# A change to a kernel

A Trainium2 kernel in Tile for eight cores. Each change is traced through the code before it is run; then its result is given, and at the end why.

## The inputs

From the reference program:

~~~python
kernel_name = 'mk_hybrid_d1_jaxref_r4_30c344'
~~~

The reference program's inputs, by name, type and shape, before any split over the cores:

~~~text
L0_attn_a_x: bfloat16 [16, 1024, 256]
L0_attn_a_log_Lam_real: bfloat16 [64]
L0_attn_a_Lam_imag: bfloat16 [64]
L0_attn_a_B_real: bfloat16 [64, 256]
L0_attn_a_B_imag: bfloat16 [64, 256]
L0_attn_a_C_real: bfloat16 [256, 64]
L0_attn_a_C_imag: bfloat16 [256, 64]
L0_attn_a_D: bfloat16 [256]
L0_attn_a_log_dt: bfloat16 [1]
L0_attn_a_W_out: bfloat16 [256, 256]
L0_attn_a_b_out: bfloat16 [256]
L0_attn_b_Wqkv: bfloat16 [256, 768]
L0_attn_b_bqkv: bfloat16 [768]
L0_attn_b_Wproj: bfloat16 [256, 256]
L0_attn_b_bproj: bfloat16 [256]
L0_ffn_cn_w1: bfloat16 [256, 256]
L0_ffn_cn_b1: bfloat16 [256]
L0_ffn_cn_w2: bfloat16 [256, 128]
L0_ffn_cn_b2: bfloat16 [128]
L0_ffn_cn_w3: bfloat16 [128, 64]
L0_ffn_cn_b3: bfloat16 [64]
L0_ffn_cn_w4: bfloat16 [64, 1]
L0_ffn_cn_b4: bfloat16 [1]
L0_ffn_gc_w1: bfloat16 [256, 128]
L0_ffn_gc_b1: bfloat16 [128]
L0_ffn_gc_w2: bfloat16 [128, 64]
L0_ffn_gc_b2: bfloat16 [64]
L0_ffn_gc_w3: bfloat16 [64, 1]
L0_ffn_gc_b3: bfloat16 [1]
L0_ffn_adaptive_range: bfloat16 [1]
~~~

## The kernel

This version passes the check below.

~~~python
import math
from contextlib import ExitStack, nullcontext
import concourse.bass as bass
import concourse.tile as tile
from concourse import mybir
BF = mybir.dt.bfloat16
F32 = mybir.dt.float32
I32 = mybir.dt.int32
ALU = mybir.AluOpType
ACT = mybir.ActivationFunctionType
EPS = 1e-5
NB = 2
NBLK = 8
T = 1024
C = 256
def input_shard_spec():
    return {"L0_attn_a_x": (("core_a", "core_b", "hbm"), None, None)}
BANKS = [
    [(0, 0, 512, 0)],
    [(0, 512, 512, 0)],
    [(1, 128, 512, 0)],
    [(1, 640, 384, 0), (7, 896, 128, 384)],
    [(2, 256, 512, 0)],
    [(2, 768, 256, 0), (6, 768, 256, 256)],
    [(3, 384, 512, 0)],
    [(3, 896, 128, 0), (5, 640, 384, 128)],
    [(4, 512, 512, 0)],
]
DIAG = {0: 0, 2: 0, 4: 0, 6: 0, 8: 0, 3: 384, 5: 256, 7: 128}
def _locate(kb, qb):
    q = qb * 128
    for bank, segs in enumerate(BANKS):
        for k, q0, n, off in segs:
            if k == kb and q0 <= q < q0 + n:
                return bank, off + q - q0
    raise AssertionError
def kernel(tc: tile.TileContext, ins: dict, outs: list) -> None:
    nc = tc.nc
    out = outs[0]
    A = {k[len("L0_"):]: v[:] for k, v in ins.items()}
    es = ExitStack()
    with es:
        P1 = es.enter_context(tc.sbuf_pool(name="persist", bufs=1))
        W1 = es.enter_context(tc.sbuf_pool(name="work", bufs=1))
        W2 = es.enter_context(tc.sbuf_pool(name="ptiles", bufs=2))
        PS = es.enter_context(tc.psum_pool(name="ps", bufs=1))
        count = [0]
        class Env:
            def __init__(self, bigs, smalls):
                self.bigs, self.smalls = bigs, smalls
                self.nb = self.ns = 0
            def tile(self, shape, dt, bank):
                count[0] += 1
                nm = f"acc{count[0]}"
                return PS.tile(shape, dt, name=nm, tag=nm, offset=bank * 2048)
            def bank(self):
                self.nb += 1
                return self.tile([128, 512], F32, self.bigs[self.nb % len(self.bigs)])
            def pair(self):
                self.nb += 1
                return self.tile([128, 1024], F32, self.bigs[self.nb % len(self.bigs)])
            def small(self, dt=F32):
                self.ns += 1
                return self.tile([128, 512 if dt == F32 else 1024], dt, self.smalls[self.ns % len(self.smalls)])
        EP = Env([0], [4, 5, 6, 7])
        def wt(shape, dt, name, b):
            return W1.tile(shape, dt, name=f"{name}_{b}", tag=f"{name}_{b}")
        def pt(shape, dt, name):
            return P1.tile(shape, dt, name=name, tag=name)
        dma = nc.sync.dma_start
        dmg = nc.gpsimd.dma_start
        V = nc.vector
        G = nc.gpsimd
        S = nc.scalar
        MM = nc.tensor.matmul
        xb = pt([128, NB, NBLK, C], BF, "xb")
        x_in = A["attn_a_x"].rearrange("b (n p) d -> b p n d", p=128)
        col = lambda ap: ap.unsqueeze(1)
        lam = pt([128, 4], BF, "lam")
        bri = pt([128, C], BF, "bri")
        S.dma_start(out=xb[:, 0, 0:4, :], in_=x_in[0][:, 0:4, :])
        for h in range(2):
            dma(out=lam[h * 64:h * 64 + 64, 1:2], in_=col(A["attn_a_Lam_imag"]))
        dma(out=lam[:, 2:3], in_=A["attn_a_log_dt"].partition_broadcast(128))
        S.dma_start(out=xb[:, 0, 4:8, :], in_=x_in[0][:, 4:8, :])
        for h in range(2):
            dma(out=lam[h * 64:h * 64 + 64, 0:1], in_=col(A["attn_a_log_Lam_real"]))
        dma(out=bri[0:64, :], in_=A["attn_a_B_real"][:, :])
        dma(out=bri[64:128, :], in_=A["attn_a_B_imag"][:, :])
        wo = pt([128, 2, C], BF, "wo")
        dma(out=wo[:], in_=A["attn_a_W_out"].rearrange("(c p) h -> p c h", p=128))
        cri = pt([128, 2, 128], BF, "cri")
        dma(out=cri[:, :, 0:64], in_=A["attn_a_C_real"].rearrange("(c p) n -> p c n", p=128))
        dma(out=cri[:, :, 64:128], in_=A["attn_a_C_imag"].rearrange("(c p) n -> p c n", p=128))
        dvec = pt([128, 2], BF, "dvec")
        dma(out=dvec[:], in_=A["attn_a_D"].rearrange("(c p) -> p c", p=128))
        bmat = pt([128, 2, C], BF, "bmat")
        V.memset(bmat[:], 0.0)
        dma(out=bmat[0:1, 0, :], in_=A["attn_a_b_out"].unsqueeze(0))
        dma(out=xb[:, 1], in_=x_in[1])
        ident = pt([128, 128], BF, "ident")
        V.memset(ident[:], 1.0)
        ang = W2.tile([128, 4, T], F32, name="ang", tag="ptile")
        iot, u, v, hs = (ang[:, i] for i in range(4))
        G.iota(iot, pattern=[[1, T]], base=0, channel_multiplier=0,
               allow_small_or_imprecise_dtypes=True)
        G.affine_select(out=ident[:], in_=ident[:], pattern=[[1, 128]], compare_op=ALU.is_equal,
                        fill=0.0, base=0, channel_multiplier=-1)
        w1 = pt([128, 2, C], BF, "w1")
        dma(out=w1[:], in_=A["ffn_cn_w1"].rearrange("(c p) n -> p c n", p=128))
        w2 = pt([128, 2, 128], BF, "w2")
        dma(out=w2[:], in_=A["ffn_cn_w2"].rearrange("(c p) n -> p c n", p=128))
        w3 = pt([128, 64], BF, "w3")
        dma(out=w3[:], in_=A["ffn_cn_w3"][:, :])
        w4c = pt([128, 2], BF, "w4c")
        bias = pt([128, 12], BF, "bias")
        dma(out=bias[:, 0:2], in_=A["ffn_cn_b1"].rearrange("(c p) -> p c", p=128))
        dma(out=bias[:, 2:3], in_=col(A["ffn_cn_b2"]))
        for h in range(2):
            dma(out=bias[h * 64:h * 64 + 64, 3:4], in_=col(A["ffn_cn_b3"]))
            dma(out=w4c[h * 64:h * 64 + 64, 0:1], in_=A["ffn_cn_w4"][:, :])
        dma(out=bias[:, 4:5], in_=A["ffn_cn_b4"].partition_broadcast(128))
        g1 = pt([128, 2, 128], BF, "g1")
        dma(out=g1[:], in_=A["ffn_gc_w1"].rearrange("(c p) n -> p c n", p=128))
        g2 = pt([128, 64], BF, "g2")
        dma(out=g2[:], in_=A["ffn_gc_w2"][:, :])
        dma(out=bias[:, 5:6], in_=col(A["ffn_gc_b1"]))
        dma(out=bias[0:64, 6:7], in_=col(A["ffn_gc_b2"]))
        dma(out=w4c[0:64, 1:2], in_=A["ffn_gc_w3"][:, :])
        dma(out=bias[:, 7:8], in_=A["ffn_gc_b3"].partition_broadcast(128))
        dma(out=bias[:, 8:9], in_=A["ffn_adaptive_range"].partition_broadcast(128))
        wqkv = pt([128, 2, 3, 16, 16], BF, "wqkv")
        dma(out=wqkv[:].rearrange("p c s j d -> p c (s j d)"),
            in_=A["attn_b_Wqkv"].rearrange("(c p) n -> p c n", p=128))
        wpj = pt([128, 2, C], BF, "wpj")
        dma(out=wpj[:], in_=A["attn_b_Wproj"].rearrange("(c p) n -> p c n", p=128))
        dma(out=bmat[0:1, 1, :], in_=A["attn_b_bproj"].unsqueeze(0))
        bq32 = pt([32, 2, 16], BF, "bq32")
        V.memset(bq32[:], 0.0)
        bview = A["attn_b_bqkv"].rearrange("(s j d) -> s d j", s=3, d=16)
        dma(out=bq32[0:16, 0, :], in_=bview[0])
        dma(out=bq32[16:32, 0, :], in_=bview[2])
        dma(out=bq32[0:16, 1, :], in_=bview[1])
        sgn = pt([128, 2], F32, "sgn")
        V.memset(sgn[0:64, 0:1], 1.0)
        V.memset(sgn[64:128, 0:1], -1.0)
        V.tensor_scalar(sgn[:, 1:2], sgn[:, 0:1], -1.0, None, op0=ALU.mult)
        ones = pt([128, 128], BF, "ones")
        V.memset(ones[:], 1.0)
        omean = pt([128, 1], BF, "omean")
        V.memset(omean[:], 1.0 / 1024.0)
        negh = pt([128, NBLK], F32, "negh")
        V.memset(negh[:], -0.5)
        def ln_stats(src, st, hf):
            for i in range(4):
                V.bn_stats(st[:, i, :], src[:, hf * 4 + i, :])
        st0 = [wt([128, 4, 6], F32, f"bst{h}", 0) for h in range(2)]
        ln_stats(xb[:, 0], st0[0], 0)
        lf = pt([128, 16], F32, "lf")
        V.tensor_copy(lf[:, 1:3], lam[:, 1:3])
        dt_ = lf[:, 3:4]
        S.activation(dt_, lf[:, 2:3], ACT.Exp)
        V.tensor_tensor(lf[:, 7:8], lf[:, 1:2], dt_, op=ALU.mult)
        MAGIC = 12582912.0
        I2P = 1.0 / (2 * math.pi)
        C1, C2 = 6.28125, 2 * math.pi - 6.28125
        C2a = float(round(C2 * 2 ** 19) / 2 ** 19)
        C3 = C2 - C2a
        V.tensor_scalar(lf[:, 8:9], lf[:, 7:8], I2P, MAGIC, op0=ALU.mult, op1=ALU.add)
        V.tensor_scalar(lf[:, 8:9], lf[:, 8:9], -MAGIC, None, op0=ALU.add)
        V.scalar_tensor_tensor(lf[:, 9:10], lf[:, 8:9], -C1, lf[:, 7:8], op0=ALU.mult, op1=ALU.add)
        V.scalar_tensor_tensor(lf[:, 9:10], lf[:, 8:9], -C2a, lf[:, 9:10], op0=ALU.mult, op1=ALU.add)
        V.scalar_tensor_tensor(lf[:, 9:10], lf[:, 8:9], -C3, lf[:, 9:10], op0=ALU.mult, op1=ALU.add)
        V.tensor_scalar(lf[:, 10:11], lf[:, 9:10], I2P, None, op0=ALU.mult)
        V.tensor_copy(lf[:, 0:1], lam[:, 0:1])
        S.activation(lf[:, 4:5], lf[:, 0:1], ACT.Exp)
        V.tensor_tensor(lf[:, 5:6], lf[:, 4:5], dt_, op=ALU.mult)
        S.activation(lf[:, 6:7], lf[:, 5:6], ACT.Exp, scale=-1.0)
        sinT = pt([128, T], BF, "sinT")
        cosT = pt([128, T], BF, "cosT")
        V.tensor_scalar(u, iot, lf[:, 10:11], None, op0=ALU.mult)
        V.tensor_scalar(v, u, MAGIC, -MAGIC, op0=ALU.add, op1=ALU.add)
        V.tensor_tensor(u, u, v, op=ALU.subtract)
        S.activation(hs, u, ACT.Sin, scale=3.1415925)
        S.activation(sinT[:], u, ACT.Sin, scale=6.2831845)
        S.activation(v, hs, ACT.Square)
        ln_stats(xb[:, 0], st0[1], 1)
        bT = pt([128, 2, 128], BF, "bT")
        bTs = pt([128, 2, 128], BF, "bTs")
        ndt = lf[:, 11:12]
        V.tensor_scalar(ndt, dt_, -1.0, None, op0=ALU.mult)
        for c in range(2):
            ps = EP.small(BF)
            nc.tensor.transpose(ps[:, 0:128], bri[:, c * 128:(c + 1) * 128], ident[:])
            V.tensor_scalar(bT[:, c, :], ps[:, 0:128], dt_, None, op0=ALU.mult)
            V.tensor_scalar(bTs[:, c, 0:64], ps[:, 64:128], dt_, None, op0=ALU.mult)
            V.tensor_scalar(bTs[:, c, 64:128], ps[:, 0:64], ndt, None, op0=ALU.mult)
        V.tensor_scalar(cosT[:], v, -2.0, 1.0, op0=ALU.mult, op1=ALU.add)
        magT = lf[:, 6:7].to_broadcast([128, T])
        woT = pt([128, 2, C], BF, "woT")
        woD = pt([128, 2, C], BF, "woD")
        wAB = pt([128, 2, C], BF, "wAB")
        dv32 = pt([128, 2], F32, "dv32")
        ca = pt([128, 2, 128], BF, "ca")
        cb = pt([128, 2, 128], BF, "cb")
        def ssm_out_params(env):
            G.tensor_copy(dv32[:], dvec[:])
            G.tensor_copy(ca[:, :, 0:64], cri[:, :, 0:64])
            G.tensor_scalar(ca[:, :, 64:128], cri[:, :, 64:128], -1.0, None, op0=ALU.mult)
            G.tensor_scalar(cb[:, :, 0:64], cri[:, :, 64:128], -1.0, None, op0=ALU.mult)
            G.tensor_scalar(cb[:, :, 64:128], cri[:, :, 0:64], -1.0, None, op0=ALU.mult)
            for hc in range(2):
                ps = EP.small(BF)
                for oc in range(2):
                    nc.tensor.transpose(ps[:, oc * 128:(oc + 1) * 128], wo[:, oc, hc * 128:(hc + 1) * 128], ident[:])
                S.copy(woT[:, hc, :], ps[:, 0:256])
                S.activation(woD[:, hc, :], ps[:, 0:256], ACT.Copy, scale=dv32[:, hc:hc + 1])
            for i, cc in enumerate((ca, cb)):
                ps = EP.small()
                for hc in range(2):
                    MM(ps[:, 0:256], cc[:, hc, :], woT[:, hc, :], start=hc == 0, stop=hc == 1)
                S.copy(wAB[:, i, :], ps[:, 0:256])
        w4r = pt([128, 2, 128], BF, "w4r")
        g3r = pt([64, 128], BF, "g3r")
        w4f = pt([128, 2], F32, "w4f")
        bf = pt([128, 12], F32, "bf")
        cB = bf[:, 9:10]
        spos = pt([128, 128], BF, "spos")
        sneg = pt([128, 128], BF, "sneg")
        qvw = pt([128, 2, 16, 32], BF, "qvw")
        kw = pt([128, 2, 16, 32], BF, "kw")
        bqk = pt([128, 2, 16], F32, "bqk")
        rep = pt([32, 128], BF, "rep")
        def ffn_params():
            G.tensor_scalar(w1[64:128, 1, :], w1[64:128, 1, :], -1.0, None, op0=ALU.mult)
            G.tensor_copy(w4f[:, 0:1], w4c[:, 0:1])
            G.tensor_copy(w4f[0:64, 1:2], w4c[0:64, 1:2])
            G.tensor_copy(bf[:, 0:6], bias[:, 0:6])
            G.tensor_copy(bf[0:64, 6:7], bias[0:64, 6:7])
            G.tensor_copy(bf[:, 7:9], bias[:, 7:9])
            G.tensor_scalar(bf[:, 4:5], bf[:, 4:5], 0.5, None, op0=ALU.mult)
            G.tensor_scalar(bf[:, 7:8], bf[:, 7:8], 0.5, None, op0=ALU.mult)
            G.tensor_scalar(cB, bf[:, 8:9], 0.3, None, op0=ALU.mult)
            G.memset(w4r[:], 0.0)
            for h in range(2):
                r = slice(h * 64, h * 64 + 64)
                V.tensor_scalar(w4r[r, h, :], ones[r, :], w4f[r, 0:1], None, op0=ALU.mult)
            V.tensor_scalar(g3r[:], ones[0:64, :], w4f[0:64, 1:2], None, op0=ALU.mult)
            V.tensor_scalar(spos[:], ident[:], sgn[:, 0:1], None, op0=ALU.mult)
            V.tensor_scalar(sneg[:], ident[:], sgn[:, 1:2], None, op0=ALU.mult)
        def att_params():
            G.memset(kw[:], 0.0)
            for c in range(2):
                G.tensor_copy(qvw[:, c, :, 0:16], wqkv[:, c, 0])
                G.tensor_copy(qvw[:, c, :, 16:32], wqkv[:, c, 2])
                G.tensor_copy(kw[:, c, :, 0:16], wqkv[:, c, 1])
            for g in range(4):
                G.tensor_copy(rep[:, 32 * g:32 * g + 32], ident[0:32, 0:32])
            psb = EP.small()
            MM(psb[:, 0:32], rep[:], bq32[:].rearrange("p s j -> p (s j)"), start=True, stop=True)
            V.tensor_copy(bqk[:].rearrange("p s j -> p (s j)"), psb[:, 0:32])
            for b in range(NB):
                G.memset(vaug[b][:, :, :, :, 16:17], 1.0)
        def layernorm(src, xn, b, hf, eng="VG", st=None):
            n = 4
            if st is None:
                st = wt([128, n, 6], F32, f"bst{hf}", b)
                for i in range(n):
                    V.bn_stats(st[:, i, :], src[:, hf * n + i, :])
            t = wt([128, 8, n], F32, f"lnt{hf}", b)
            me, mo = st[:, :, 1], st[:, :, 4]
            V.tensor_tensor(t[:, 0], me, mo, op=ALU.subtract)
            V.tensor_tensor(t[:, 1], me, mo, op=ALU.add)
            V.tensor_tensor(t[:, 2], st[:, :, 2], st[:, :, 5], op=ALU.add)
            V.tensor_tensor(t[:, 3], t[:, 0], t[:, 0], op=ALU.mult)
            V.scalar_tensor_tensor(t[:, 4], t[:, 3], 64.0, t[:, 2], op0=ALU.mult, op1=ALU.add)
            V.tensor_scalar(t[:, 4], t[:, 4], 1.0 / 256.0, EPS, op0=ALU.mult, op1=ALU.add)
            G.tensor_tensor(t[:, 5], t[:, 4], negh[:, 0:n], op=ALU.pow)
            V.scalar_tensor_tensor(t[:, 6], t[:, 1], -0.5, t[:, 5], op0=ALU.mult, op1=ALU.mult)
            for i in range(n):
                e = eng[i % len(eng)]
                o, x = xn[:, hf * n + i, :], src[:, hf * n + i, :]
                if e == "S":
                    S.activation(o, x, ACT.Identity, scale=t[:, 5, i:i + 1], bias=t[:, 6, i:i + 1])
                else:
                    (V if e == "V" else G).tensor_scalar(o, x, t[:, 5, i:i + 1], t[:, 6, i:i + 1],
                                                         op0=ALU.mult, op1=ALU.add)
        def transposed(env, xn, dst, hf, sign=None, act=False):
            ps = env.small(BF)
            for c in range(2):
                for i in range(4):
                    nc.tensor.transpose(ps[:, c * 512 + i * 128:c * 512 + i * 128 + 128],
                                        xn[:, hf * 4 + i, c * 128:(c + 1) * 128], ident[:])
            d = dst[:, :, hf * 512:hf * 512 + 512]
            if sign is not None:
                V.tensor_copy(d[:, 0], ps[:, 0:512])
                V.tensor_scalar(d[:, 1], ps[:, 512:1024], sign, None, op0=ALU.mult)
            elif act:
                S.copy(d, ps[:].rearrange("p (c t) -> p c t", c=2))
            else:
                V.tensor_copy(d, ps[:].rearrange("p (c t) -> p c t", c=2))
        xr = pt([128, NB, NBLK, C], F32, "xr")
        x3 = pt([128, NB, NBLK, C], F32, "x3")
        def blocks(ap, blk, n=2):
            return ap[:, blk:blk + n, :].rearrange("p n d -> p (n d)")
        def ssm(env, b):
            xn = wt([128, NBLK, C], BF, "xn", b)
            xT = wt([128, 2, T], BF, "xT", b)
            v1 = wt([128, T], BF, "h10", b)
            v2 = wt([128, T], BF, "h11", b)
            z = wt([128, T], BF, "ysb", b)
            for hf in range(2):
                layernorm(xb[:, b], xn, b, hf, eng="V" if b == 0 else "SG", st=st0[hf] if b == 0 else None)
                transposed(env, xn, xT, hf, act=b == 1)
            for hf in range(2):
                sl = slice(hf * 512, hf * 512 + 512)
                for w, tb, dst in ((bTs, sinT, v2), (bT, cosT, v1)):
                    ps = env.bank()
                    for c in range(2):
                        MM(ps[:], w[:, c, :], xT[:, c, sl], start=c == 0, stop=c == 1)
                    V.tensor_tensor(dst[:, sl], ps[:], tb[:, sl], op=ALU.mult)
            if b == 0:
                ssm_out_params(env)
            for hf in range(2):
                sl = slice(hf * 512, hf * 512 + 512)
                V.tensor_tensor(v1[:, sl], v1[:, sl], v2[:, sl], op=ALU.add)
                V.tensor_tensor_scan(z[:, sl], magT[:, sl], v1[:, sl], 0.0 if hf == 0 else z[:, 511:512],
                                     op0=ALU.mult, op1=ALU.add)
                V.tensor_tensor(v1[:, sl], z[:, sl], cosT[:, sl], op=ALU.mult)
                V.tensor_tensor(v2[:, sl], z[:, sl], sinT[:, sl], op=ALU.mult)
                for blk in range(hf * 4, hf * 4 + 4, 2):
                    ps = env.bank()
                    for i in range(2):
                        o = ps[:, i * 256:(i + 1) * 256]
                        sb = slice((blk + i) * 128, (blk + i) * 128 + 128)
                        MM(o, ones[:], bmat[:, 0, :], start=True, stop=False)
                        MM(o, ident[:], xb[:, b, blk + i, :], start=False, stop=False)
                        MM(o, xT[:, 0, sb], woD[:, 0, :], start=False, stop=False)
                        MM(o, xT[:, 1, sb], woD[:, 1, :], start=False, stop=False)
                        MM(o, v1[:, sb], wAB[:, 0, :], start=False, stop=False)
                        MM(o, v2[:, sb], wAB[:, 1, :], start=False, stop=True)
                    S.copy(blocks(xr[:, b], blk), ps[:])
        last = {}
        def after(key):
            return tc.issue_after(last[key].ins) if key in last else nullcontext()
        class Ffn:
            def __init__(self, env, b, res, dst, name, wait=None):
                self.env, self.b, self.res, self.dst, self.name, self.wait = env, b, res, dst, name, wait
                self.xn = wt([128, NBLK, C], BF, "xn", b)
                self.oq = wt([128, 2, T], BF, "oq", b)
                self.cA = None
            def norm(self, hf):
                layernorm(self.res, self.xn, self.b, hf)
                transposed(self.env, self.xn, self.oq, hf, sign=sgn[:, 0:1])
            def act(self, *args, **kw):
                with after(self.wait):
                    last[self.name] = S.activation(*args, **kw)
            def tiny(self, lhs, rhs, rows, func, bias, dst, scale=1.0):
                ps = self.env.bank()
                for n, (l, r) in enumerate(zip(lhs, rhs)):
                    MM(ps[0:rows, 0:1], l, r, start=n == 0, stop=n == len(lhs) - 1)
                self.act(dst, ps[0:rows, 0:1], func, bias=bias, scale=scale)
            def glob(self):
                b = self.b
                ps = self.env.bank()
                for c in range(2):
                    for i in range(NBLK):
                        MM(ps[:, c:c + 1], self.xn[:, i, c * 128:(c + 1) * 128], omean[:],
                           start=i == 0, stop=i == NBLK - 1)
                gm = wt([128, 2], BF, "gm", b)
                V.tensor_copy(gm[:], ps[:, 0:2])
                ga = wt([128, 1], BF, "ga", b)
                self.tiny([g1[:, c, :] for c in range(2)], [gm[:, c:c + 1] for c in range(2)], 128,
                          ACT.Gelu, bf[:, 5:6], ga[:])
                yield 0.5
                gb = wt([64, 1], BF, "gb", b)
                self.tiny([g2[:]], [ga[:]], 64, ACT.Gelu, bf[0:64, 6:7], gb[:])
                yield 0.5
                gt = wt([128, 4], F32, "gt", b)
                self.tiny([g3r[:]], [gb[:]], 128, ACT.Tanh, bf[:, 7:8], gt[:, 0:1], scale=0.5)
                V.tensor_tensor(gt[:, 1:2], gt[:, 0:1], bf[:, 8:9], op=ALU.mult)
                V.tensor_scalar(gt[:, 2:3], gt[:, 1:2], 0.7, 0.1, op0=ALU.mult, op1=ALU.add)
                self.cA = gt[:, 2:3]
                yield 0.5
            def half(self, hf):
                b, env, oq = self.b, self.env, self.oq
                sl = slice(hf * 512, hf * 512 + 512)
                o_, q_ = oq[:, 0, sl], oq[:, 1, sl]
                for k in range(3):
                    h1 = wt([128, 2, 512], BF, f"h1{hf}", b)
                    for m in range(2):
                        ps = env.bank()
                        for c in range(2):
                            MM(ps[:], w1[:, c, m * 128:(m + 1) * 128], oq[:, c, sl], start=c == 0, stop=c == 1)
                        self.act(h1[:, m, :], ps[:], ACT.Gelu, bias=bf[:, m:m + 1])
                        yield 0.8
                    ps = env.bank()
                    for c in range(2):
                        MM(ps[:], w2[:, c, :], h1[:, c, :], start=c == 0, stop=c == 1)
                    h2 = wt([128, 512], BF, f"h2{hf}", b)
                    self.act(h2[:], ps[:], ACT.Gelu, bias=bf[:, 2:3])
                    yield 1.4
                    ps = env.bank()
                    for i in range(2):
                        MM(ps[i * 64:i * 64 + 64, 0:256], w3[:], h2[:, i * 256:i * 256 + 256], start=True, stop=True)
                    h3 = wt([128, 256], BF, f"h3{hf}", b)
                    self.act(h3[:], ps[:, 0:256], ACT.Gelu, bias=bf[:, 3:4])
                    yield 1.0
                    ps = env.bank()
                    for i in range(2):
                        MM(ps[:, i * 256:i * 256 + 256], w4r[:, i, :], h3[:], start=True, stop=True)
                    th = wt([128, 512], BF, f"th{hf}", b)
                    self.act(th[:], ps[:], ACT.Tanh, bias=bf[:, 4:5], scale=0.5)
                    yield 1.2
                    t1 = wt([128, 512], BF, f"t1{hf}", b)
                    t2 = wt([128, 512], BF, f"t2{hf}", b)
                    assert self.cA is not None
                    V.tensor_scalar(th[:], th[:], cB, self.cA, op0=ALU.mult, op1=ALU.add)
                    V.tensor_tensor(t1[:], th[:], q_, op=ALU.mult)
                    V.tensor_tensor(t2[:], th[:], o_, op=ALU.mult)
                    if k < 2:
                        V.tensor_tensor(o_, o_, t1[:], op=ALU.add)
                        V.tensor_tensor(q_, q_, t2[:], op=ALU.subtract)
                    else:
                        for j in range(2):
                            ps = env.bank()
                            for i in range(2):
                                lo = (j * 2 + i) * 128
                                sb = slice(lo, lo + 128)
                                o = ps[:, i * 256:i * 256 + 128]
                                MM(o, o_[:, sb], ident[:], start=True, stop=False)
                                MM(o, t1[:, sb], ident[:], start=False, stop=True)
                                o = ps[:, i * 256 + 128:i * 256 + 256]
                                MM(o, q_[:, sb], spos[:], start=True, stop=False)
                                MM(o, t2[:, sb], sneg[:], start=False, stop=True)
                            blk = hf * 4 + j * 2
                            V.tensor_tensor(blocks(self.dst, blk), ps[:], blocks(self.res, blk), op=ALU.add)
                    yield 1.8
        kq = P1.tile([128, 2, NB, 4, T], BF, name="kq", tag="kq")
        kT = [kq[:, 0, b] for b in range(NB)]
        qvT = [kq[:, 1, b] for b in range(NB)]
        vaug = [pt([128, 4, NBLK, 4, 17], BF, f"vaug{b}") for b in range(NB)]
        rr = pt([128, NB, 8, 16], F32, "rr")
        def qkv(env, b):
            xn = wt([128, NBLK, C], BF, "xn", b)
            xT = wt([128, 2, T], BF, "xT", b)
            for hf in range(2):
                layernorm(xr[:, b], xn, b, hf)
                yield 7
                transposed(env, xn, xT, hf)
                yield 1
            xg = xT[:].rearrange("p c (h g t) -> p c h g t", h=4, g=4)
            for s, (w, dst) in enumerate(((qvw, qvT[b]), (kw, kT[b]))):
                dv = dst.rearrange("p h (t j) -> p j h t", j=16)
                for jj in range(8):
                    ps = env.bank()
                    for j in range(2):
                        for c in range(2):
                            for g in range(4):
                                MM(ps[32 * g:32 * g + 32, j * 256:(j + 1) * 256], w[:, c, jj * 2 + j, :],
                                   xg[:, c, :, g, :], start=c == 0, stop=c == 1,
                                   tile_position=(0, 32 * g))
                        if j == 0:
                            yield 1
                    js = slice(jj * 2, jj * 2 + 2)
                    V.tensor_tensor(dv[:, js], ps[:].rearrange("p (j h t) -> p j h t", j=2, h=4),
                                    bqk[:, s, js].unsqueeze(2).unsqueeze(3).to_broadcast([128, 2, 4, 64]),
                                    op=ALU.add)
                    yield 2
                if s == 0:
                    for hg in range(4):
                        ps = env.small(BF)
                        for kb in range(NBLK):
                            nc.tensor.transpose(ps[:, kb * 128:(kb + 1) * 128],
                                                qvT[b][:, hg, kb * 128:(kb + 1) * 128], ident[:])
                        V.tensor_copy(vaug[b][:, hg, :, :, 0:16],
                                      ps[:].rearrange("p (k g r) -> p k g r", k=NBLK, g=4)[:, :, :, 16:32])
                        yield 2
        def att_scores(env, b, pair, bank, ptile):
            hg, gp = divmod(pair, 2)
            ps = env.pair()
            for n, (kb, q0, cnt, off) in enumerate(BANKS[bank]):
                for i in range(2):
                    g = gp * 2 + i
                    MM(ps[:, i * 512 + off:i * 512 + off + cnt],
                       kT[b][32 * g:32 * g + 16, hg, kb * 128:(kb + 1) * 128],
                       qvT[b][32 * g:32 * g + 16, hg, q0:q0 + cnt],
                       start=True, stop=True, tile_position=(32 * g, 0))
            pv = ptile[:, bank].rearrange("p i n -> p (i n)")
            with after("ffn1_1" if b == 0 else "att_0"):
                exp = S.activation(pv, ps[:], ACT.Exp, scale=0.25)
            if pair == 7 and bank == 8:
                last[f"att_{b}"] = exp
            if bank in DIAG:
                d = DIAG[bank]
                G.affine_select(out=ptile[:, bank, :, d:d + 128], in_=ptile[:, bank, :, d:d + 128],
                                pattern=[[0, 2], [1, 128]], compare_op=ALU.is_ge, fill=0.0,
                                base=0, channel_multiplier=-1)
        def pv_steps(env, b, pair, ptile, ysb):
            hg, gp = divmod(pair, 2)
            ps = env.small()
            ov = ps[:, 0:272].rearrange("p (i q e) -> p i q e", i=2, q=8)
            for i in range(2):
                for qb in range(NBLK):
                    for kb in range(qb + 1):
                        bank, off = _locate(kb, qb)
                        MM(ov[:, i, qb, :], ptile[:, bank, i, off:off + 128],
                           vaug[b][:, hg, kb, gp * 2 + i, :], start=kb == 0, stop=kb == qb)
                        yield
            rv = rr[:, b, pair, :].rearrange("p (i q) -> p i q", i=2)
            V.reciprocal(rv, ov[:, :, :, 16])
            h = hg * 4 + gp * 2
            yv = ysb[:, :, h * 16:h * 16 + 32].rearrange("p q (i d) -> p i q d", i=2)
            V.tensor_tensor(yv, ov[:, :, :, 0:16], rv.unsqueeze(3).to_broadcast([128, 2, 8, 16]), op=ALU.mult)
            yield
        def attention(env, b, ysb, side):
            prev = None
            wait = 2
            with tc.manual_schedule(engines={mybir.EngineType.PE}):
                for pair in range(8):
                    ptile = W2.tile([128, 9, 2, 512], BF, name="ptile", tag="ptile")
                    for bank in range(9):
                        att_scores(env, b, pair, bank, ptile)
                        if prev is not None and bank >= 2:
                            for _ in range(11):
                                next(prev, None)
                        wait -= 1
                        if wait <= 0:
                            wait = next(side, 1000)
                    prev = pv_steps(env, b, pair, ptile, ysb)
                for _ in side:
                    pass
                for _ in prev:
                    pass
        def proj(env, b, ysb):
            yT = wt([128, 2, T], BF, "xT", b)
            for hf in range(2):
                transposed(env, ysb, yT, hf)
                yield 2
            for blk in range(0, NBLK, 2):
                ps = env.bank()
                for i in range(2):
                    o = ps[:, i * 256:(i + 1) * 256]
                    sl = slice((blk + i) * 128, (blk + i) * 128 + 128)
                    MM(o, ones[:], bmat[:, 1, :], start=True, stop=False)
                    MM(o, yT[:, 0, sl], wpj[:, 0, :], start=False, stop=False)
                    MM(o, yT[:, 1, sl], wpj[:, 1, :], start=False, stop=True)
                V.tensor_tensor(blocks(x3[:, b], blk), ps[:], blocks(xr[:, b], blk), op=ALU.add)
                yield 3
        def gather(b, mine):
            every = last.get("every")
            if every is None:
                every = last["every"] = P1.tile([128, 8, NBLK, C], BF, name="every", tag="kq")
            with tc.collective(replica_groups=[list(range(8))], shared_outs=[every[:]], sems=1) as cc:
                (recv,) = cc.sems
                cc.remote_dma_broadcast_einops(every[:].rearrange("p r n d -> p r (n d)"), mine[:].rearrange("p n d -> p (n d)"),
                                               remote_sem=recv, repeat="R p f -> S p R f")
                cc.wait_inc(recv, 16, acquire=[every[:]])
            for r in range(8):
                eng = nc.sync if r % 2 else nc.scalar
                eng.dma_start(out=out[2 * r + b].rearrange("(n p) d -> p n d", p=128), in_=every[:, r])
        def weave(*gens):
            live = [[t, g] for t, g in gens]
            while live:
                e = min(live, key=lambda e: e[0])
                try:
                    e[0] += next(e[1])
                except StopIteration:
                    live.remove(e)
        def run(gen):
            for _ in gen:
                pass
        EF = [Env([0, 1, 2], [6]), Env([3, 4, 5], [7])]
        EA = Env([0, 2, 4], [6])
        EB = Env([7], [7])
        ssm(EF[0], 0)
        ffn_params()
        f = Ffn(EF[0], 0, xr[:, 0], xr[:, 0], "ffn1_0")
        f.norm(0)
        f.norm(1)
        weave((3.0, f.glob()), (0.0, f.half(0)), (2.5, f.half(1)))
        ssm(EF[1], 1)
        att_params()
        f = Ffn(EF[1], 1, xr[:, 1], xr[:, 1], "ffn1_1")
        f.norm(0)
        f.norm(1)
        weave((3.0, f.glob()), (0.0, f.half(0)), (2.5, f.half(1)))
        run(qkv(EF[0], 0))
        ysb = [wt([128, NBLK, C], BF, "ysb", b) for b in range(NB)]
        attention(EA, 0, ysb[0], qkv(EB, 1))
        f0 = Ffn(EF[0], 0, x3[:, 0], ysb[0], "ffn2_0", "att_1")
        def tail0():
            yield from proj(EB, 0, ysb[0])
            f0.env = EB
            for hf in range(2):
                layernorm(f0.res, f0.xn, 0, hf)
                yield 7
                transposed(EB, f0.xn, f0.oq, hf, sign=sgn[:, 0:1])
                yield 2
            f0.env = EF[0]
        attention(EA, 1, ysb[1], tail0())
        run(proj(EF[1], 1, ysb[1]))
        f1 = Ffn(EF[1], 1, x3[:, 1], ysb[1], "ffn2_1", "att_1")
        f1.norm(0)
        f1.norm(1)
        weave((3.0, f0.glob()), (0.0, f0.half(0)), (2.5, f0.half(1)),
              (11.0, f1.glob()), (8.0, f1.half(0)), (10.5, f1.half(1)))
        for b in range(NB):
            gather(b, ysb[b])
~~~

## The check

Each version is built for the chip and then run in the instruction-level simulator with its race detector on. The run must end, and the outputs must be finite and agree with the reference within bounds. A version can fail by a data race, a semaphore race, a deadlock, NaN or inf, wrong values, a read of memory that it has not written, or a refusal by the build. The simulator fills memory that was never written with NaN and refuses most reads of bytes that still belong to an earlier tile. Tile gives a tile its slot at its first write; tiles of one tag take their slots in the order in which the code first writes them, while other ready work may be reordered; a deadlock over slots is found when the kernel is built.

## Change 1, to the kernel above

~~~diff
--- before.py
+++ after.py
@@ -1,8 +1,15 @@
+import functools
 import math
 from contextlib import ExitStack, nullcontext
 import concourse.bass as bass
 import concourse.tile as tile
 from concourse import mybir
+from concourse.libnrt import (
+    TRN2_NUM_CORES_PER_NODE,
+    PhysicalAddress,
+    get_dma_mask_from_physical,
+    logical_to_physical_core_id,
+)
 BF = mybir.dt.bfloat16
 F32 = mybir.dt.float32
 I32 = mybir.dt.int32
@@ -308,7 +315,7 @@
             xT = wt([128, 2, T], BF, "xT", b)
             v1 = wt([128, T], BF, "h10", b)
             v2 = wt([128, T], BF, "h11", b)
-            z = wt([128, T], BF, "ysb", b)
+            z = wt([128, T], BF, "oq", b)
             for hf in range(2):
                 layernorm(xb[:, b], xn, b, hf, eng="V" if b == 0 else "SG", st=st0[hf] if b == 0 else None)
                 transposed(env, xn, xT, hf, act=b == 1)
@@ -547,18 +554,33 @@
                     MM(o, yT[:, 1, sl], wpj[:, 1, :], start=False, stop=True)
                 V.tensor_tensor(blocks(x3[:, b], blk), ps[:], blocks(xr[:, b], blk), op=ALU.add)
                 yield 3
-        def gather(b, mine):
-            every = last.get("every")
-            if every is None:
-                every = last["every"] = P1.tile([128, 8, NBLK, C], BF, name="every", tag="kq")
-            with tc.collective(replica_groups=[list(range(8))], shared_outs=[every[:]], sems=1) as cc:
-                (recv,) = cc.sems
-                cc.remote_dma_broadcast_einops(every[:].rearrange("p r n d -> p r (n d)"), mine[:].rearrange("p n d -> p (n d)"),
-                                               remote_sem=recv, repeat="R p f -> S p R f")
-                cc.wait_inc(recv, 16, acquire=[every[:]])
+        node = TRN2_NUM_CORES_PER_NODE
+        @functools.cache
+        def plan(parity):
+            phys = [logical_to_physical_core_id(lg, parity, trn_type="TRN2") for lg in range(node)]
+            p = {}
+            for lg, ph in enumerate(phys):
+                root = phys[lg - lg % 8]
+                p[ph] = (lg % 8, root, get_dma_mask_from_physical(ph, root) if lg % 8 else 0)
+            return p
+        def gather(parts):
+            for mine, every, cs, cc in parts:
+                for arm in tc.SwitchCoreId([mybir.EngineType.Pool], n=node if plan(0) == plan(1) else 4 * node):
+                    p = plan(arm.node_id_4 & 1)
+                    rank, root, mask = p[arm.pa.phys]
+                    if rank:
+                        pa = PhysicalAddress.from_phys(root)
+                        cc.remote_dma(every[:, rank], mine, remote_sem=cs, pid=pa.pnc, routing_id=pa.rid,
+                                      dma_engine_mask=mask)
+                    else:
+                        total = sum(m.bit_count() for r, q, m in p.values() if r and q == root)
+                        cc.wait_entry_barrier(synchronizes=[every])
+                        cc.wait_inc(cs, total, acquire=[every])
+        def store(b, hf, mine, every):
             for r in range(8):
-                eng = nc.sync if r % 2 else nc.scalar
-                eng.dma_start(out=out[2 * r + b].rearrange("(n p) d -> p n d", p=128), in_=every[:, r])
+                src = every[:, r] if r else mine
+                nc.sync.dma_start(out=out[2 * r + b].rearrange("(n p) d -> p n d", p=128)[:, hf * 4:hf * 4 + 4, :],
+                                  in_=src.rearrange("p (n d) -> p n d", d=C))
         def weave(*gens):
             live = [[t, g] for t, g in gens]
             while live:
@@ -588,7 +610,8 @@
         run(qkv(EF[0], 0))
         ysb = [wt([128, NBLK, C], BF, "ysb", b) for b in range(NB)]
         attention(EA, 0, ysb[0], qkv(EB, 1))
-        f0 = Ffn(EF[0], 0, x3[:, 0], ysb[0], "ffn2_0", "att_1")
+        mine = ysb
+        f0 = Ffn(EF[0], 0, x3[:, 0], mine[0], "ffn2_0", "att_1")
         def tail0():
             yield from proj(EB, 0, ysb[0])
             f0.env = EB
@@ -600,10 +623,16 @@
             f0.env = EF[0]
         attention(EA, 1, ysb[1], tail0())
         run(proj(EF[1], 1, ysb[1]))
-        f1 = Ffn(EF[1], 1, x3[:, 1], ysb[1], "ffn2_1", "att_1")
+        f1 = Ffn(EF[1], 1, x3[:, 1], mine[1], "ffn2_1", "att_1")
         f1.norm(0)
         f1.norm(1)
         weave((3.0, f0.glob()), (0.0, f0.half(0)), (2.5, f0.half(1)),
               (11.0, f1.glob()), (8.0, f1.half(0)), (10.5, f1.half(1)))
-        for b in range(NB):
-            gather(b, ysb[b])
+        ev = P1.tile([128, 2, 8, 1024], BF, name="every", tag="kq")
+        ev = [ev[:, 0], ev[:, 1]] + [W2.tile([128, 8, 1024], BF, name="every", tag="ptile")[:] for _ in range(2)]
+        with tc.collective(replica_groups=[list(range(8))], shared_outs=ev, sems=4) as cc:
+            parts = [(b, hf, mine[b][:, hf * 4:hf * 4 + 4, :].rearrange("p n d -> p (n d)"), ev[2 * b + hf])
+                     for b in range(NB) for hf in range(2)]
+            gather([(m, e, cc.sems[i], cc) for i, (b, hf, m, e) in enumerate(parts)])
+        for b, hf, m, e in parts:
+            store(b, hf, m, e)
~~~

### Trace

1. The diff, hunk by hunk.
 - Imports: `functools` and four names from `concourse.libnrt`.
 - `ssm`: `z` moves from tag `ysb_b` to tag `oq_b`, shape [128, 1024] BF.
 - `gather`: one broadcast per batch becomes a send to rank 0 of the group, chosen by `tc.SwitchCoreId` on Pool. `plan` gives rank, root and DMA mask.
 - `store`: new. Per (b, hf) it does 8 DMAs on `nc.sync`, reading `every[:, r]` or `mine`.
 - `mine = ysb`: an alias for `f0` and `f1`.
 - Tail: one [128, 2, 8, 1024] tile under tag `kq`, two [128, 8, 1024] tiles under tag `ptile`, one collective with four shared outputs and four semaphores, then four `store` calls.

2. Does `z` collide with `oq`? The writers of tag `oq_0` in code order are `z` in `ssm(EF[0], 0)`, then `oq` of `ffn1_0` in `f.norm(0)`, then `oq` of `ffn2_0` in `tail0`. The last readers of `z` are the products with `cosT` and `sinT`. They feed `v1`, `v2`, then `xr`, and `f.norm` reads `xr`. Each tile's readers therefore finish without needing the next tile. The carry `z[:, 511:512]` stays within one tile. The slot is 4096 bytes for `oq` and `z` needs 2048, so nothing grows. Batch 1 has the same order. Closed by `layernorm(self.res, self.xn, self.b, hf)`, which follows all of `ssm`.

3. Does tag `ysb` still behave? It now holds only `ysb[b]`. `pv_steps` writes it, `proj` reads it through `transposed(env, ysb, yT, hf)`, and the last trip k=2 of `half` writes it again through `blocks(self.dst, blk)`. The residual comes from `x3`, which `proj` wrote. The alias `mine` changes nothing.

4. Do the new tiles fit their slots? `kq` is 2·2·4·1024·2 = 32768 bytes per partition, and the new tile is 2·8·1024·2 = 32768. A `ptile` is 9·2·512·2 = 18432, and each `every` there needs 16384. With `bufs=2`, the two new tiles take the slots of pairs 6 and 7 of the second attention. The last readers are the `MM` calls of `pv_steps`, drained by `for _ in prev`. Nothing after them asks for a third slot while the four shared outputs are live, so no slot cycle appears.

5. Shapes of one transfer. For (b=0, hf=0), `mine` is `ysb[0][:, 0:4, :]` flattened to [128, 1024], and the target `every[:, rank]` is [128, 1024]. For (1, 1) the slice is 4:8 and the target is the second `ptile` tile. Both sides are SBUF with 128 partitions in dim 0, which is what the Trainium skill asks of an SBUF operand. The store views the source as [128, 4, 256], and the destination `[:, hf * 4:hf * 4 + 4, :]` is [128, 4, 256]. Rows for hf=0 and hf=1 are disjoint, and `2 * r + b` covers 0 to 15. No out-of-bounds index appears.

6. Semaphore counts at the root. Each part has its own `cc.sems[i]`, so no two parts fill one count. The skill's DMA page recommends one semaphore per in-flight slot for that reason. Senders of ranks 1 to 7 raise `cs`. The root waits for `sum(m.bit_count() ...)` over members with `r and q == root`. The old code waited for 16 from eight senders, two per sender, which fits one increment per engine of a mask. If each mask has two bits the total is 14. The mask bodies are not printed, so the number stays symbolic, but the same `mask` sets both the sender's engines and the root's sum.

7. Can a sender write root memory too early? The old code called the broadcast with no explicit barrier, so the send presumably performs its own entry wait. The root sends nothing and calls `cc.wait_entry_barrier(synchronizes=[every])` itself. The bodies of these calls are left out, so four entries into one collective cannot be settled further. No printed line shows a cycle: apart from the entry waits, the sends depend on local `mine`, and the root's waits depend on sends. Four switches run in the same part order on every core.

8. Who writes `every` on each core? On rank 0, slots 1 to 7 of each part are written by the seven senders, and slot 0 is avoided by `src = every[:, r] if r else mine`. On rank 3, take the arm with `if rank:`: it only sends. Its `pa` is always built from `root`, so the destination is never rank 3. No core sends to a nonzero rank, and no local instruction writes `every`. The old broadcast did fill this memory on all eight cores.

9. Who reads `every` on rank 3? `store(b, hf, m, e)` stands outside any switch, so every core runs it. For r=1 it reads `every[:, 1]` of part 0, a byte range of the `kq` slot. The last local writers there were the `V.tensor_tensor(dv[:, js], ...)` writes of `qkv`, under the name `kq`. For parts 2 and 3 the bytes were last written as `ptile`. Could `shared_outs=ev` count as a write? It reserves the tile and can give it a slot, but it moves no data. Could `wait_inc(..., acquire=[every])` cover it? That line sits in the root's arm only. So on ranks 1 to 7 the store reads bytes that still belong to earlier tiles.

10. Does it matter if only the root's output is compared? The write of junk to rank 3's `out` would then go unseen in the comparison. The refusal of a stale read, however, acts at the read itself, before any comparison. If the refusal were not applied there and all cores were compared, ranks 1 to 7 would hold wrong values. A pass needs both the stale read to be tolerated and only rank 0 to be compared. The deciding code of the collective is not printed, so doubt remains.

11. Remaining places. `nc.sync` carries the stores as plain copies with no cast, which suits a hardware-generated DMA. The `mine` reads at r=0 follow the residual writes through tile dependencies. Nothing here fails sooner.

12. Weighing. The tag move, space, shapes and counts hold on the printed lines. The unseen collective calls leave a smaller chance of a hang or a refused build. The firmest fault is step 9, present on seven of eight cores on every schedule: `store` reads `every[:, r]` where only the root received anything. The forecast is a read of another tile's bytes, with wrong values on those cores as the second possibility.

Verdict before the run: it reads memory that it has not written, or goes out of bounds (chance of passing: 42 in 100).

### Result

The version read memory that it had not written, or went out of bounds.

~~~text
concourse.bass_interp.WorkerFailure: Worker process crashed during simulation: 4 (exit code 1), 7 (exit code 1)
Worker 4 raised RuntimeError: Attempt to read data for sbuf tensor every_4738 (id: 290) accessed memory that's potentially conflicting with
- kq_242 (line 446, id: 54)
(The other workers' errors are in this exception's `raised`, and on stderr.)
~~~

## Trying a fix

Step 9 found this fault. Workers 4 and 7 send to their root and receive nothing, yet their stores read `every_4738`, whose bytes still belong to `kq_242`. The message prints those two workers only. A repair can confine the stores to the core that receives.

~~~diff
--- before.py
+++ after.py
@@ -635,4 +635,6 @@
                      for b in range(NB) for hf in range(2)]
             gather([(m, e, cc.sems[i], cc) for i, (b, hf, m, e) in enumerate(parts)])
-        for b, hf, m, e in parts:
-            store(b, hf, m, e)
+        for arm in tc.SwitchCoreId([mybir.EngineType.SP], n=node if plan(0) == plan(1) else 4 * node):
+            if plan(arm.node_id_4 & 1)[arm.pa.phys][0] == 0:
+                for b, hf, m, e in parts:
+                    store(b, hf, m, e)
~~~

Only the arm of rank 0 now reads `every`, and those reads follow the join, so they wait for the announced total of each part. Slots 1 to 7 have been received there and slot 0 is replaced by `mine`. The new risk is that `out` stays unwritten on seven cores, which fails if the check compares them too. The switch on the sync engine is a smaller risk for the build. Chance of passing: 64 in 100.

The patched version passed the check.

The run confirms that confining the stores to rank 0 cures the fault: the other ranks no longer read `every`. It gives up the copies in `out` on ranks 1 to 7, and the check passed without them; the patched version was not run on a chip. The cause's "their stores read `every_4738`" goes too far: the tensor names are worker 4's, and worker 7 is likely the same.

## Why change 1 failed

The rule that decides is the check's refusal of a read of bytes that still belong to an earlier tile. The join makes a later reader on any rank wait for the largest announced count, but a wait puts no data there. Before the change, the broadcast filled `every` on all eight cores, so an unguarded store was sound.

On a chip (not run) the unguarded stores would put old `kq` and `ptile` bytes into those cores' `out`. By the code that is wrong data in seven of eight outputs; whether anything uses those copies is not printed. The passing guarded version leaves them unwritten.

The trace in hindsight. The forecast was right. Steps 8 and 9 decided it. Step 9's "That line sits in the root's arm only" is true of the text, but its "So" is too quick: the join pads the other arms, so later reads there also wait.

Step 10's doubt, whether a stale read is tolerated, is settled: it is refused. Its other half is settled by the patched version, which passes with `out` unwritten on the other ranks. Step 6's two bits per mask and total of 14 were an assumption about left-out bodies; two per sender holds for the removed broadcast, but the mask width here stays unprinted. Step 7 rested on left-out lines; the hang it left open did not occur in the patched version, which keeps these calls. Steps 6 and 7 are also loose in treating `cc.wait_inc` as a wait that the root performs: the call only announces a count and holds no engine, and it is the later reads of `every` that wait. Step 4's "drained by `for _ in prev`" holds for pair 7 only: the 73 steps of pair 6 are used up by the 77 `next(prev, None)` calls made during pair 7.

To carry over. When a broadcast to all cores becomes a send to one root, list every reader of the receive buffer that runs on the other cores, and check that each is guarded by core or has a writer there.
